# A change to a kernel

A Trainium2 kernel in Tile for eight cores. Each change is traced through the code before it is run; then its result is given, and at the end why.

## The inputs

From the reference program:

~~~python
kernel_name = 'mk_macaron_d1_jaxref_r4_bfeb35'
_drawn_inputs = setup_float32
def setup_float32(seed: int=0):
    np.random.seed(seed)
    _w = jnp.asarray
    def _L0_attn_setup():
        import jax, jax.numpy as jnp
        import numpy as np
        B, S, D = (4, 1024, 256)
        H = 16
        HD = D // H
        def feature_map(x):
            return jnp.exp(-jnp.square(x) * 0.5)
        key = jax.random.key(0)
        ks = jax.random.split(key, 9)
        s = 1.0 / np.sqrt(D)
        return {'x': jax.random.normal(ks[0], (B, S, D), dtype=jnp.float32), 'Wq': jax.random.normal(ks[1], (D, D), dtype=jnp.float32) * s, 'bq': jax.random.normal(ks[2], (D,), dtype=jnp.float32) * s, 'Wk': jax.random.normal(ks[3], (D, D), dtype=jnp.float32) * s, 'bk': jax.random.normal(ks[4], (D,), dtype=jnp.float32) * s, 'Wv': jax.random.normal(ks[5], (D, D), dtype=jnp.float32) * s, 'bv': jax.random.normal(ks[6], (D,), dtype=jnp.float32) * s, 'Wo': jax.random.normal(ks[7], (D, D), dtype=jnp.float32) * s, 'bo': jax.random.normal(ks[8], (D,), dtype=jnp.float32) * s}
    _L0_attn_in = _L0_attn_setup()
    def _L0_ffn_setup():
        import jax, jax.numpy as jnp
        import numpy as np
        CAPACITY_FACTOR = 1.25
        key = jax.random.key(0)
        k1, k2, k3, k4 = jax.random.split(key, 4)
        B, T, D, F, E = (4, 1024, 256, 1024, 8)
        s = 0.02
        return {'x': jax.random.normal(k1, (B, T, D), dtype=jnp.float32), 'wg': jax.random.normal(k2, (D, E), dtype=jnp.float32) * s, 'W1': jax.random.normal(k3, (E, D, F), dtype=jnp.float32) * s, 'b1': jnp.zeros((E, F), dtype=jnp.float32), 'W2': jax.random.normal(k4, (E, F, D), dtype=jnp.float32) * s, 'b2': jnp.zeros((E, D), dtype=jnp.float32)}
    _L0_ffn_in = _L0_ffn_setup()
    _d = {'L0_attn_x': _L0_attn_in['x'], 'L0_attn_Wq': _L0_attn_in['Wq'], 'L0_attn_bq': _L0_attn_in['bq'], 'L0_attn_Wk': _L0_attn_in['Wk'], 'L0_attn_bk': _L0_attn_in['bk'], 'L0_attn_Wv': _L0_attn_in['Wv'], 'L0_attn_bv': _L0_attn_in['bv'], 'L0_attn_Wo': _L0_attn_in['Wo'], 'L0_attn_bo': _L0_attn_in['bo'], 'L0_ffn_wg': _L0_ffn_in['wg'], 'L0_ffn_W1': _L0_ffn_in['W1'], 'L0_ffn_b1': _L0_ffn_in['b1'], 'L0_ffn_W2': _L0_ffn_in['W2'], 'L0_ffn_b2': _L0_ffn_in['b2']}
    _x0 = _d['L0_attn_x']
    _d['L0_attn_x'] = jax.random.normal(jax.random.fold_in(jax.random.key(0), 1), (8, 512, 256), dtype=_x0.dtype)
    del _x0
    return _d
def setup_float32(seed=0):
    import zlib
    import numpy as np
    out = dict(_drawn_inputs(seed))
    spreads = {'L0_ffn_b1': (0.0, 0.8), 'L0_ffn_b2': (0.0, 0.776)}
    factors = {'L0_attn_bq': 5.461,
     'L0_attn_bk': 5.699,
     'L0_attn_bo': 7.665,
     'L0_ffn_wg': 3.876,
     'L0_ffn_W1': 5.173,
     'L0_ffn_W2': 4.786}
    for name, (base, spread) in spreads.items():
        noise = np.random.default_rng([zlib.crc32(name.encode()), seed]).standard_normal(out[name].shape)
        drawn = base * np.exp(spread * noise) if base else spread * noise
        out[name] = jnp.asarray(drawn.astype(out[name].dtype))
    for name, factor in factors.items():
        out[name] = (out[name] * factor).astype(out[name].dtype)
    return out
def setup_inputs():
    return {k: jnp.asarray(v).astype(jnp.bfloat16) for k, v in setup_float32(0).items()}
~~~

## The kernel

This version passes the check below. Lines that stand in the diff are not repeated here, as marked.

~~~python
from concourse import bass, mybir
from concourse.replica_groups import get_dma_mask_from_physical, logical_to_physical_core_id
from concourse.libnrt import PhysicalAddress
F32 = mybir.dt.float32
BF = mybir.dt.bfloat16
FP = mybir.dt.float16
I32 = mybir.dt.int32
ACT = mybir.ActivationFunctionType
ALU = mybir.AluOpType
AX = mybir.AxisListType
ENG = mybir.EngineType
E, D, F, T, NT, CAP = 8, 256, 1024, 512, 4, 641
W = 512
NB = 3
WF = 160
WG = 256
GROUP = [list(range(8))]
def input_shard_spec():
    return {"L0_attn_x": (("core_a", "core_b", "hbm"), None, None)}
def kernel(tc, ins, outs):
    nc = tc.nc
    x = ins["L0_attn_x"]
    out = outs[0]
    PE, SC, V, G = nc.tensor, nc.scalar, nc.vector, nc.gpsimd
    with (
        tc.sbuf_pool(name="const", bufs=1) as cp,
        tc.sbuf_pool(name="wk", bufs=1) as wk,
        tc.sbuf_pool(name="hp", bufs=2) as hp,
        tc.psum_pool(name="ps", bufs=1) as pp,
        tc.manual_schedule(engines={ENG.PE, ENG.Activation, ENG.DVE, ENG.Pool}),
    ):
        def bank(shape, dt, name):
            return pp.tile(shape, dt, name=name, tag="b", bufs=8)
        def fbank(name):
            return bank([128, W], F32, name)
        pidv = nc.sync.partition_id()
        x_sb = wk.tile([128, NT, D], BF, name="x_sb")
        xin = x[0].rearrange("(t p) d -> p t d", p=128)
        nc.sync.dma_start(out=x_sb[:, 0:2, :], in_=xin[:, 0:2, :])
        SC.dma_start(out=x_sb[:, 2:4, :], in_=xin[:, 2:4, :])
        wg_sb = cp.tile([128, 2, E], BF, name="wg_sb")
        SC.dma_start(out=wg_sb[:], in_=ins["L0_ffn_wg"].rearrange("(p k) e -> p k e", k=2))
        rows = cp.tile([64, 128], BF, name="rows")
# ... lines 44 to 51 stand in the diff
        def load_w1(e):
            src = ins["L0_ffn_W1"][e].rearrange("(p k) f -> p k f", k=2)
            for k in range(2):
                nc.sync.dma_start(out=w1_sb[e][:, k, :], in_=src[:, k, :])
        def load_w2(e):
            src = ins["L0_ffn_W2"][e].rearrange("(f p) d -> p f d", p=128)
            for k in range(2):
                nc.sync.dma_start(out=w2_sb[e][:, 4 * k : 4 * k + 4, :], in_=src[:, 4 * k : 4 * k + 4, :])
        load_w1(0)
        for e in range(E):
            if e + 1 < E:
                load_w1(e + 1)
            load_w2(e)
# ... lines 65 to 87 stand in the diff
        cmat = cp.tile([128, 2, D + 2], BF, name="cmat")
        for k in range(2):
            G.affine_select(out=cmat[:, k, 0:D], in_=cm0[:], pattern=[[1, D]], compare_op=ALU.not_equal,
                            fill=1.0 - 1.0 / D, base=-k, channel_multiplier=-2)
        G.memset(cmat[:, :, D : D + 2], 1.0 / D)
        iota = cp.tile([128, E, W], FP, name="iota")
# ... lines 94 to 103 stand in the diff
        pid = G.partition_id()
        sreg = {"pe": [PE.shape_register(i) for i in range(32)],
                "act": [SC.shape_register(i) for i in range(32)],
                "dve": [V.shape_register(i) for i in range(32)]}
        def bc(ap, shape):
            return ap.to_broadcast(shape)
        def rsqrt(dst, var, scale):
# ... lines 111 to 117 stand in the diff
            eq = wk.tile(SH, F32, name=f"eq{L}")
            V.tensor_tensor(out=eq[:], in0=lg, in1=bc(mx[:], SH), op=ALU.is_ge)
            V.tensor_tensor(out=eq[:], in0=eq[:], in1=bc(desc[:], SH), op=ALU.mult)
            m2 = wk.tile([128, NT, 1], F32, name=f"m2{L}")
            V.tensor_reduce(out=m2[:, :, 0], in_=eq[:], axis=AX.X, op=ALU.max)
            oh = wk.tile(SH, FP, name=f"oh{L}")
            V.tensor_tensor(out=oh[:], in0=bc(desc[:], SH), in1=bc(m2[:], SH), op=ALU.is_equal)
            step = wk.tile(SH, FP, name=f"step{L}")
            V.tensor_tensor(out=step[:], in0=bc(desc[:], SH), in1=bc(m2[:], SH), op=ALU.is_lt)
# ... lines 127 to 141 stand in the diff
            ob = wk.tile([128, NT], F32, name=f"ob{L}")
            V.tensor_reduce(out=ob[:], in_=obase[:], axis=AX.X, op=ALU.add)
            lc = wk.tile(SH, F32, name=f"lc{L}")
            V.tensor_tensor(out=lc[:], in0=lg, in1=bc(mx[:], SH), op=ALU.subtract)
            cnt = wk.tile([1, E], I32, name=f"cnt{L}")
            V.tensor_scalar(out=cnt[:], in0=pr[0:1, 0, :], scalar1=1.0, scalar2=None, op0=ALU.max)
            ohs = wk.tile(SH, F32, name=f"ohs{L}")
            V.tensor_tensor(out=ohs[:], in0=pr[:, 1 : 1 + NT, :], in1=oh[:], op=ALU.mult)
            xw = wk.tile([1, 1], I32, name=f"xw{L}")
            V.tensor_reduce(out=xw[:], in_=pr[0:1, 0, :], axis=AX.X, op=ALU.max)
            rk = wk.tile([128, NT], F32, name=f"rk{L}")
            V.tensor_reduce(out=rk[:], in_=ohs[:], axis=AX.X, op=ALU.add)
# ... lines 154 to 161 stand in the diff
            return R
        def load_counts(R, eng):
            _, vals = nc.values_load_multi_w_load_instructions(
                R["cnt"][:], engines=[eng], min_val=1, max_val=T,
                skip_runtime_bounds_check_because="a count of 512 one-hot rows, raised to at least 1")
            return vals
        def shapes(R, eng, nm):
            vals = load_counts(R, {"pe": ENG.PE, "act": ENG.Activation, "dve": ENG.DVE}[nm])
            for h in range(2):
                g = range(4 * h, 4 * h + 4)
# ... lines 172 to 184 stand in the diff
        def onehot_rest(R, P, scale):
            _, (nmax,) = nc.values_load_multi_w_load_instructions(
                R["xw"][:], engines=[ENG.Pool], min_val=0, max_val=T,
                skip_runtime_bounds_check_because="the largest count of 512 one-hot rows")
            R["nmax"] = nmax
            for lo, hi in ((WF, WG), (WG, W)):
                with tc.If(nmax > lo):
                    G.iota(iota[:, :, lo:hi], pattern=[[W, E], [1, hi - lo]], base=lo - 2048, channel_multiplier=0,
                           allow_small_or_imprecise_dtypes=True)
                    for t in range(NT):
                        kw = dict(scalar2=scale[:, t : t + 1], op1=ALU.mult) if scale is not None else dict(scalar2=None)
                        G.tensor_scalar(out=P[t][:, :, lo:hi], in0=iota[:, :, lo:hi],
                                        scalar1=R["slot"][:, t : t + 1], op0=ALU.is_equal, **kw)
        def counts(R, L):
            oh, ts = R["oh"], R["ts"]
            _, R["start"] = nc.values_load_multi_w_load_instructions(
                R["sti"][:], engines=[ENG.Pool], min_val=0, max_val=T,
                skip_runtime_bounds_check_because="a prefix sum of one-hot counts over 512 rows")
            allc = wk.tile([128, 8, E], F32, name=f"allc{L}")
            with tc.collective(replica_groups=GROUP, shared_outs=[allc[:]], sems=1) as cc:
                (recv,) = cc.sems
                inc = cc.remote_dma_broadcast_einops(allc[:], ts[:, 0, :], remote_sem=recv,
                                                     repeat="R p f -> S p R f")
                cc.wait_inc(recv, inc, acquire=[allc[:]])
            R["allc"] = allc
        def capacity(R, L):
            mc = wk.tile([128, 8, E], F32, name=f"mc{L}")
            G.tensor_tensor(out=mc[:], in0=R["allc"][:], in1=bc(mask8[:], [128, 8, E]), op=ALU.mult)
            for n in (4, 2, 1):
                G.tensor_tensor(out=mc[:, 0:n, :], in0=mc[:, 0:n, :], in1=mc[:, n : 2 * n, :], op=ALU.add)
            sc2 = wk.tile(SH, F32, name=f"sc2{L}")
            G.tensor_tensor(out=sc2[:], in0=R["oh"][:], in1=bc(mc[:, 0:1, :], SH), op=ALU.mult)
            for n in (4, 2, 1):
                G.tensor_tensor(out=sc2[:, :, 0:n], in0=sc2[:, :, 0:n], in1=sc2[:, :, n : 2 * n], op=ALU.add)
            gr = wk.tile([128, NT], F32, name=f"gr{L}")
            G.tensor_tensor(out=gr[:], in0=sc2[:, :, 0], in1=R["rk"][:], op=ALU.add)
            G.tensor_scalar(out=gr[:], in0=gr[:], scalar1=float(CAP), scalar2=0.5, op0=ALU.is_lt, op1=ALU.mult)
            cw = wk.tile([128, NT, 1], FP, name=f"cw{L}")
            G.tensor_tensor(out=cw[:, :, 0], in0=R["sm"][:], in1=gr[:], op=ALU.mult)
            R["cw"] = cw
        def softmax_sum(R, L):
            sc1 = wk.tile(SH, F32, name=f"sc1{L}")
            V.tensor_tensor(out=sc1[:], in0=R["oh"][:], in1=bc(R["ts"][:, 1:2, :], SH), op=ALU.mult)
            cr = wk.tile([128, NT], F32, name=f"cr{L}")
            V.tensor_reduce(out=cr[:], in_=sc1[:], axis=AX.X, op=ALU.add)
            comp = wk.tile([128, NT, 1], FP, name=f"comp{L}")
            V.tensor_tensor(out=comp[:, :, 0], in0=cr[:], in1=R["rk"][:], op=ALU.add)
            R["comp"] = comp
            sm = wk.tile([128, NT], F32, name=f"sm{L}")
            V.tensor_reduce(out=sm[:], in_=R["ex"][:], axis=AX.X, op=ALU.add)
            V.reciprocal(out=sm[:], in_=sm[:])
            R["sm"] = sm
        def row_of(col, name):
            pc = fbank("p" + name)
            for t in range(NT):
                PE.matmul(pc[:, t * 128 : (t + 1) * 128], lhsT=col[:, t, :].to_broadcast([128, 128]), rhs=idf[:],
                          start=True, stop=True, skip_group_check=True)
            r = wk.tile([128, T], FP, name=name, tag=name[:-1])
            SC.copy(out=r[:], in_=pc[:])
            return r
# ... lines 245 to 259 stand in the diff
            hook = lambda *key: hooks.get(key, lambda: None)()
            def gather_mm(e):
                for k in range(2):
                    psx[e, k] = fbank(f"psx{L}_{e}_{k}")
                    for t in range(NT):
                        PE.matmul(psx[e, k][:].shape_from_register(spe[e]), lhsT=xl(t, k),
                                  rhs=P[t][:, e, :].shape_from_register(spe[e]), start=(t == 0), stop=(t == NT - 1))
            def gather_ev(e):
                xg[e] = hp.tile([128, 2, W], BF, name=f"xg{L}_{e}", tag="xg", bufs=3)
                for k in range(2):
                    V.tensor_copy(out=xg[e][:, k, :].shape_from_register(sdv[e]),
                                  in_=psx[e, k][:].shape_from_register(sdv[e]))
            def up(e, pr_):
                if e not in h:
                    h[e] = hp.tile([128, 8, W], BF, name=f"h{L}_{e}", tag="h")
                    h[e, 1] = hp.tile([128, NB, W], FP, name=f"hb{L}_{e}", tag="hb")
                for f in (2 * pr_, 2 * pr_ + 1):
                    ps = fbank(f"psh{L}_{e}_{f}")
                    for k in range(2):
                        PE.matmul(ps[:].shape_from_register(spe[e]), lhsT=w1_sb[e][:, k, f * 128 : (f + 1) * 128],
                                  rhs=xg[e][:, k, :].shape_from_register(spe[e]), start=(k == 0), stop=(k == 1))
                    if f < NB:
                        V.tensor_scalar(out=h[e, 1][:, f, :].shape_from_register(sdv[e]),
                                        in0=ps[:].shape_from_register(sdv[e]), scalar1=b1c(e, f), scalar2=None,
                                        op0=ALU.add)
                    else:
                        SC.activation(out=h[e][:, f, :].shape_from_register(sac[e]),
                                      in_=ps[:].shape_from_register(sac[e]), func=ACT.Gelu, bias=b1c(e, f))
            def up_last(e):
                SC.activation(out=h[e][:, 0:NB, :].shape_from_register(sac4[e]),
                              in_=h[e, 1][:].shape_from_register(sac4[e]), func=ACT.Gelu)
            def down(e, f):
                if f == FO[0]:
                    psy[e] = [fbank(f"psy{L}_{e}_{k}") for k in range(2)]
                for k in range(2):
                    PE.matmul(psy[e][k][:].shape_from_register(spe[e]), lhsT=w2_sb[e][:, f, k::2],
                              rhs=h[e][:, f, :].shape_from_register(spe[e]), start=(f == FO[0]), stop=(f == FO[-1]))
            def down_ev(e):
                for k in range(2):
                    if e == E - 1 and k == 1:
                        SC.activation(out=ysta[:, e, k, :].shape_from_register(sac[e]),
                                      in_=psy[e][k][:].shape_from_register(sac[e]), func=ACT.Identity, bias=b2c(e, k))
                    else:
                        V.tensor_scalar(out=ysta[:, e, k, :].shape_from_register(sdv[e]),
                                        in0=psy[e][k][:].shape_from_register(sdv[e]), scalar1=b2c(e, k), scalar2=None,
                                        op0=ALU.add)
                if e < E - 1:
                    G.tensor_copy(out=yc[:, :, bass.ds(R["start"][e], WF)], in_=ysta[:, e, :, 0:WF])
                if e == E - 2:
                    with tc.If(R["nmax"] > WF):
                        for u in range(E - 1):
                            G.tensor_copy(out=yc[:, :, bass.ds(R["start"][u], W)], in_=ysta[:, u, :, :])
                if e == E - 1:
                    for k in range(2):
# ... lines 314 to 328 stand in the diff
            for e in range(E):
                for i, p in enumerate(PO):
                    if e + 1 < E:
                        up(e + 1, p)
                    down(e, FO[2 * i])
                    down(e, FO[2 * i + 1])
                if e + 1 < E:
                    up_last(e + 1)
                if e + 3 < E:
                    gather_mm(e + 3)
                hook(e, "d")
                down_ev(e)
                if e + 3 < E:
                    gather_ev(e + 3)
                hook(e)
        xT = wk.tile([128, 2, T], BF, name="xT")
        pst = [bank([128, T], BF, f"pst{k}") for k in range(2)]
        for k in range(2):
            for t in range(NT):
                PE.transpose(out=pst[k][:, t * 128 : (t + 1) * 128], in_=x_sb[:, t, k::2], identity=idb[:])
        V.tensor_copy(out=xT[:, 0, :], in_=pst[0][:])
# ... lines 350 to 356 stand in the diff
                PE.matmul(psl[:, NT + 1 + k2, :], lhsT=cmat[:, k, k2:D:2], rhs=wg_sb[:, k, :], start=(k == 0),
                          stop=(k == 1), skip_group_check=True)
        for t in range(NT):
            for k in range(2):
                PE.matmul(psl[:, t, :], lhsT=xT[:, k, t * 128 : (t + 1) * 128], rhs=wg_sb[:, k, :],
                          start=(k == 0), stop=(k == 1), skip_group_check=True)
        st1 = wk.tile([128, NT, 6], F32, name="st1")
        mv1 = wk.tile([128, NT, 2], F32, name="mv1")
        for t in range(NT):
            V.bn_stats(out=st1[:, t, :], in_=x_sb[:, t, :])
        for t in range(NT):
            V.bn_aggr(out=mv1[:, t, :], in_=st1[:, t, :])
        wgs = cp.tile([128, 1, E], F32, name="wgs")
        V.tensor_copy(out=wgs[:, 0, :], in_=psl[:, NT, :])
        lg1 = wk.tile(SH, F32, name="lg1")
        V.tensor_tensor(out=lg1[:], in0=bc(mv1[:, :, 0:1], SH), in1=bc(wgs[:], SH), op=ALU.mult)
        V.tensor_tensor(out=lg1[:], in0=psl[:, 0:NT, :], in1=lg1[:], op=ALU.subtract)
# ... lines 374 to 388 stand in the diff
        for k in range(2):
            PE.transpose(out=psb[:, 64 + 8 * k : 72 + 8 * k], in_=rows2[:, k::2], identity=idb[0:8, 0:8])
        cols = cp.tile([128, 80], F32, name="cols")
# ... lines 392 to 412 stand in the diff
        HT = T // 2
        hs = [slice(0, HT), slice(HT, T)]
        accc = []
        def residual1():
            for i in range(2):
                a = bank([128, 2, HT], F32, f"accc{i}")
                for k2 in range(2):
                    for k in range(2):
# ... lines 421 to 429 stand in the diff
            psc = bank([128, D + 2], F32, f"psc{c}")
            for k in range(2):
                PE.matmul(psc[:], lhsT=yc[:, k, c * 128 : (c + 1) * 128], rhs=cmat[:, k, :], start=(k == 0),
                          stop=(k == 1), skip_group_check=True)
            eng = V.tensor_copy if c % 2 == 0 else SC.copy
            eng(out=ysc[:, c, :], in_=psc[:])
        sq = [hp.tile([128, 2, HT], BF, name=f"sqx{i}", tag="sq") for i in range(2)]
        rb = [hp.tile([128, 1, HT], F32, name=f"rb{i}", tag="rb") for i in range(2)]
        xn2 = [hp.tile([128, 2, HT], FP, name=f"xn2{i}", tag="xn2") for i in range(2)]
        s4 = [hp.tile([128, 4, HT], FP, name=f"s4{i}", tag="s4") for i in range(2)]
# ... lines 440 to 479 stand in the diff
        def a_co(i):
            pco[i] = bank([128, 2, HT], F32, f"pco{i}")
            for m in range(2):
# ... lines 483 to 495 stand in the diff
        junk = wk.tile([128, NT, D], BF, name="junk")
        def ln3(i):
            if i == 0:
                psl2[0] = bank([128, NT, E], F32, "psl2")
            for t in (2 * i, 2 * i + 1):
                for k in range(2):
                    PE.matmul(psl2[0][:, t, :], lhsT=x3b[:, k, t * 128 : (t + 1) * 128], rhs=wgc[:, k, :],
                              start=(k == 0), stop=(k == 1), skip_group_check=True)
            for t in (2 * i, 2 * i + 1):
                pcs[t] = bank([128, D], F32, f"pcs{t}")
                for k in range(2):
                    PE.matmul(pcs[t][:], lhsT=x3b[:, k, t * 128 : (t + 1) * 128], rhs=cmat[:, k, 0:D],
                              start=(k == 0), stop=(k == 1), skip_group_check=True)
        def ln3_sq(i):
            for t in (2 * i, 2 * i + 1):
                SC.activation(out=junk[:, t, :], in_=pcs[t][:], func=ACT.Square, accum_out=ssq[:, t : t + 1])
        def ln3_ev(i):
# ... lines 513 to 535 stand in the diff
                PE.matmul(pmean[:, t : t + 1], lhsT=R1["PT"][:, c, t * 128 : (t + 1) * 128], rhs=ysc[:, c, D : D + 1],
# ... lines 537 to 565 stand in the diff
                a = bank([128, D], F32, f"po{t}")
                for k in range(2):
# ... lines 568 to 576 stand in the diff
            for k in range(2):
                PE.transpose(out=pt[:, k, :], in_=yc[:, k, c * 128 : (c + 1) * 128], identity=idb[:])
            eng = V.tensor_copy if c % 2 == 0 else SC.copy
            eng(out=ys[:, c, :].rearrange("p (a k) -> p k a", k=2), in_=pt[:])
        fin = [wk.tile([128, D], BF, name=f"fin{t}") for t in range(NT)]
        every = [wk.tile([128, E, W], BF, name=f"every{t}", tag=f"P{t}") for t in range(NT)]
        for t in range(NT):
            for c in range(NT):
                PE.matmul(po[t][:], lhsT=R2["PT"][:, c, t * 128 : (t + 1) * 128], rhs=ys[:, c, :], start=False,
                          stop=(c == NT - 1), skip_group_check=True)
            if t % 2 == 0:
                V.tensor_scalar(out=fin[t][:], in0=po[t][:], scalar1=mean2[:, t, :], scalar2=None, op0=ALU.add)
            else:
                SC.activation(out=fin[t][:], in_=po[t][:], func=ACT.Identity, bias=mean2[:, t, :])
        with tc.collective(replica_groups=GROUP, shared_outs=[v[:, :, 0:D] for v in every], sems=NT) as cc:
            for arm in tc.SwitchCoreId([ENG.Pool], n=128):
                r = arm.logical % 8
                first = arm.logical - r
                phys = [logical_to_physical_core_id(first + i, arm.node_id_4) for i in range(8)]
                dst = PhysicalAddress.from_phys(phys[0])
                masks = [get_dma_mask_from_physical(p, phys[0]) for p in phys]
                for t in range(NT):
                    cc.remote_dma(every[t][:, r, 0:D], fin[t][:], remote_sem=cc.sems[t], pid=dst.pnc,
                                  routing_id=dst.rid, dma_engine_mask=masks[r])
                if r == 0:
                    for t in range(NT):
                        cc.wait_inc(cc.sems[t], sum(bin(m).count("1") for m in masks), acquire=[every[t][:, :, 0:D]])
        with tc.If(pidv == 0):
            for t in range(NT):
                nc.sync.dma_start(out=out[:, t * 128 : (t + 1) * 128, :].rearrange("r p d -> p r d"),
                                  in_=every[t][:, :, 0:D])
~~~

## The check

Each version is built for the chip and then run in the instruction-level simulator with its race detector on. The run must end, and the outputs must be finite and agree with the reference within bounds. A version can fail by a data race, a semaphore race, a deadlock, NaN or inf, wrong values, a read of memory that it has not written, or a refusal by the build. The simulator fills memory that was never written with NaN and refuses most reads of bytes that still belong to an earlier tile. Tile gives a tile its slot at its first write; tiles of one tag take their slots in the order in which the code first writes them, while other ready work may be reordered; a deadlock over slots is found when the kernel is built. The race detector takes semaphore waits and drains, with what follows from them, as order. Queue order serves between TensorE's matmuls and transposes, except in the row-tile case below; on another engine it does not order a compute instruction's write after an earlier compute instruction's read, whatever the distance. It also counts as data races, when nothing orders them, two engines on one PSUM bank and 32-partition quadrant, reads included; two matmuls from different row tiles of one tiling mode into one bank and quadrant; and two Pool instructions in which different Q7 cores both read or both write the same 16 partitions, the cores being counted from each operand's start partition. A wait on an engine's compute instruction covers its earlier compute instructions. Most reads of SBUF or PSUM bytes last written under another tensor's name are refused, padding included.

## Change 1, to the kernel above

~~~diff
--- before.py
+++ after.py
@@ -44,8 +44,7 @@
         SC.dma_start(out=rows[:], in_=ins["L0_ffn_b1"].rearrange("e (f p) -> (e f) p", p=128))
         rows2 = cp.tile([8, D], BF, name="rows2")
         SC.dma_start(out=rows2[:], in_=ins["L0_ffn_b2"][:, :])
-        rows3 = cp.tile([6, 128], BF, name="rows3")
-        rows4 = cp.tile([1, D], BF, name="rows4")
+        brow = cp.tile([128, 4, D], BF, name="brow")
         w1_sb = [cp.tile([128, 2, F], BF, name=f"w1_{e}") for e in range(E)]
         w2_sb = [cp.tile([128, 8, D], BF, name=f"w2_{e}") for e in range(E)]
         wa = {n: cp.tile([128, 2, D], BF, name="wa_" + n) for n in "qkvo"}
@@ -65,23 +64,24 @@
         for n in "qkv":
             nc.sync.dma_start(out=wa[n][:], in_=ins["L0_attn_W" + n].rearrange("(p k) f -> p k f", k=2))
         nc.sync.dma_start(out=wa["o"][:], in_=ins["L0_attn_Wo"].rearrange("(k p) f -> p k f", p=128))
-        for i, n in enumerate(("q", "k", "v")):
-            nc.sync.dma_start(out=rows3[2 * i : 2 * i + 2, :], in_=ins["L0_attn_b" + n].rearrange("(k p) -> k p", p=128))
-        nc.sync.dma_start(out=rows4[:], in_=ins["L0_attn_bo"].rearrange("(o d) -> o d", o=1))
+        for i, n in enumerate("qkvo"):
+            nc.sync.dma_start(out=brow[0:1, i, :], in_=ins["L0_attn_b" + n].rearrange("(o d) -> o d", o=1))
         SC.preload_act_table_set("natural_log_exp_and_others")
-        ones = cp.tile([128, 128], FP, name="ones")
-        V.memset(ones[:], 1.0)
+        ones2 = cp.tile([128, D], FP, name="ones2")
+        V.memset(ones2[:], 1.0)
+        ones = ones2[:, 0:128]
+        V.memset(brow[:].rearrange("p a b -> p (a b)").bitcast(F32), 0.0)
         cm0 = cp.tile([128, D], BF, name="cm0")
         V.memset(cm0[:], -1.0 / D)
         eps = cp.tile([128, 1], F32, name="eps")
         V.memset(eps[:], 1e-5)
         idf = cp.tile([128, 128], FP, name="idf")
-        G.affine_select(out=idf[:], in_=ones[:], pattern=[[-1, 128]], compare_op=ALU.is_equal,
+        G.affine_select(out=idf[:], in_=ones, pattern=[[-1, 128]], compare_op=ALU.is_equal,
                         fill=0.0, base=0, channel_multiplier=1)
         desc = cp.tile([128, 1, E], F32, name="desc")
         G.iota(desc[:, 0, :], pattern=[[-1, E]], base=E, channel_multiplier=0, allow_small_or_imprecise_dtypes=True)
         tri = cp.tile([128, 128], FP, name="tri")
-        G.affine_select(out=tri[:], in_=ones[:], pattern=[[1, 128]], compare_op=ALU.is_gt,
+        G.affine_select(out=tri[:], in_=ones, pattern=[[1, 128]], compare_op=ALU.is_gt,
                         fill=0.0, base=0, channel_multiplier=-1)
         base_f = cp.tile([128, 1, E], F32, name="base_f")
         G.iota(base_f[:, 0, :], pattern=[[W, E]], base=-2048, channel_multiplier=0, allow_small_or_imprecise_dtypes=True)
@@ -94,10 +94,10 @@
         G.iota(iota[:, :, 0:WF], pattern=[[W, E], [1, WF]], base=-2048, channel_multiplier=0,
                allow_small_or_imprecise_dtypes=True)
         tri8 = cp.tile([128, 8, 8], F32, name="tri8")
-        G.affine_select(out=tri8[:], in_=ones[:, 0:64].rearrange("p (a b) -> p a b", b=8),
+        G.affine_select(out=tri8[:], in_=ones2[:, 0:64].rearrange("p (a b) -> p a b", b=8),
                         pattern=[[1, 8], [-1, 8]], compare_op=ALU.is_gt, fill=0.0, base=0, channel_multiplier=0)
         ysta = wk.tile([128, E, 2, W], BF, name="ysta")
-        G.memset(ysta[:, :, :, 0:WF].bitcast(F32), 0.0)
+        G.memset(ysta[:].bitcast(F32), 0.0)
         idb = cp.tile([128, 128], BF, name="idb")
         V.tensor_copy(out=idb[:], in_=idf[:])
         yc = wk.tile([128, 2, 2 * W], BF, name="yc")
@@ -111,7 +111,7 @@
             SC.activation(out=dst, in_=var, func=ACT.Ln, bias=eps[:], scale=scale)
             SC.activation(out=dst, in_=dst, func=ACT.Exp, scale=-0.5)
         SH = [128, NT, E]
-        def route(lg, L):
+        def route(lg, rstd, L):
             R = {}
             mx = wk.tile([128, NT, 1], F32, name=f"mx{L}")
             V.tensor_reduce(out=mx[:, :, 0], in_=lg, axis=AX.X, op=ALU.max)
@@ -127,15 +127,15 @@
             pr = bank([128, 1 + NT, E], F32, f"pr{L}")
             pst_ = bank([128, 1, E], F32, f"pstep{L}")
             for t in range(NT):
-                PE.matmul(pr[:, 0, :], lhsT=ones[:], rhs=oh[:, t, :], start=(t == 0), stop=(t == NT - 1),
+                PE.matmul(pr[:, 0, :], lhsT=ones, rhs=oh[:, t, :], start=(t == 0), stop=(t == NT - 1),
                           skip_group_check=True)
             for t in range(NT):
                 o = pr[:, 1 + t, :]
                 for u in range(t):
-                    PE.matmul(o, lhsT=ones[:], rhs=oh[:, u, :], start=(u == 0), stop=False, skip_group_check=True)
+                    PE.matmul(o, lhsT=ones, rhs=oh[:, u, :], start=(u == 0), stop=False, skip_group_check=True)
                 PE.matmul(o, lhsT=tri[:], rhs=oh[:, t, :], start=(t == 0), stop=True, skip_group_check=True)
             for t in range(NT):
-                PE.matmul(pst_[:, 0, :], lhsT=ones[:], rhs=step[:, t, :], start=(t == 0), stop=(t == NT - 1),
+                PE.matmul(pst_[:, 0, :], lhsT=ones, rhs=step[:, t, :], start=(t == 0), stop=(t == NT - 1),
                           skip_group_check=True)
             obase = wk.tile(SH, F32, name=f"obase{L}")
             V.tensor_tensor(out=obase[:], in0=oh[:], in1=bc(base_f[:], SH), op=ALU.mult)
@@ -154,8 +154,9 @@
             slot = wk.tile([128, NT], F32, name=f"slot{L}")
             sti = wk.tile([1, E], I32, name=f"sti{L}")
             ts = wk.tile([128, 2, E], F32, name=f"ts{L}")
+            V.tensor_tensor(out=lc[:], in0=lc[:], in1=bc(rstd[:].unsqueeze(2), SH), op=ALU.mult)
+            V.tensor_tensor(out=slot[:], in0=rk[:], in1=ob[:], op=ALU.add)
             V.tensor_copy(out=ts[:, 0, :], in_=pr[:, 0, :])
-            V.tensor_tensor(out=slot[:], in0=rk[:], in1=ob[:], op=ALU.add)
             V.tensor_copy(out=sti[:], in_=pst_[0:1, 0, :])
             V.tensor_copy(out=ts[:, 1, :], in_=pst_[:, 0, :])
             R.update(oh=oh, slot=slot, rk=rk, lg=lg, mx=mx, lc=lc, cnt=cnt, xw=xw, sti=sti, ts=ts)
@@ -172,13 +173,12 @@
                 eng.move_shape([sreg[nm][i] for i in g], [[(1, vals[i])] for i in g])
                 if nm == "act":
                     eng.move_shape([sreg[nm][8 + i] for i in g], [[(1, vals[i]), (W, NB)] for i in g])
-        def softmax_terms(R, rstd, L):
-            V.tensor_tensor(out=R["lc"][:], in0=R["lc"][:], in1=bc(rstd[:].unsqueeze(2), SH), op=ALU.mult)
+        def softmax_terms(R, L):
             R["ex"] = wk.tile(SH, F32, name=f"ex{L}")
             SC.activation(out=R["ex"][:], in_=R["lc"][:], func=ACT.Exp)
             SC.preload_act_table(ACT.Gelu)
-        def onehot(R, P, scale, es):
-            for t in range(NT):
+        def onehot(R, P, scale, es, ts=range(NT)):
+            for t in ts:
                 kw = dict(scalar2=scale[:, t : t + 1], op1=ALU.mult) if scale is not None else dict(scalar2=None)
                 V.tensor_scalar(out=P[t][:, es, 0:WF], in0=iota[:, es, 0:WF],
                                 scalar1=R["slot"][:, t : t + 1], op0=ALU.is_equal, **kw)
@@ -245,15 +245,16 @@
         def comp_rows(R, L):
             cb = row_of(R["comp"], f"compb{L}")
             R["PT"] = wk.tile([128, NT, T], FP, name=f"PT{L}", tag="PT")
+            eng = V if L == 1 else G
             for c in range(NT):
-                G.tensor_scalar(out=R["PT"][:, c, :], in0=cb[:], scalar1=pcol[:, c : c + 1], scalar2=None,
+                eng.tensor_scalar(out=R["PT"][:, c, :], in0=cb[:], scalar1=pcol[:, c : c + 1], scalar2=None,
                                 op0=ALU.is_equal)
         def cw_rows(R, L):
             R["cwb"] = row_of(R["cw"], f"cwb{L}")
         def weigh(R, cs):
             for c in cs:
                 V.tensor_tensor(out=R["PT"][:, c, :], in0=R["PT"][:, c, :], in1=R["cwb"][:], op=ALU.mult)
-        def experts(R, P, xl, L, hooks):
+        def experts(R, P, scale, xl, L, hooks):
             spe, sdv = sreg["pe"], sreg["dve"]
             sac, sac4 = sreg["act"][0:8], sreg["act"][8:16]
             xg, h, psx, psy = {}, {}, {}, {}
@@ -314,15 +315,21 @@
                         V.tensor_copy(out=yc[:, k, bass.ds(R["last"], W)], in_=ysta[:, e, k, :])
             FO = [4, 5, 3, 6, 7, 0, 1, 2]
             PO = [0, 2, 1, 3]
+            onehot(R, P, scale, slice(0, 2))
+            shapes(R, V, "dve")
             gather_mm(0)
+            gather_mm(1)
+            onehot(R, P, scale, slice(2, 5), (0, 1))
             gather_ev(0)
-            gather_mm(1)
             gather_ev(1)
+            hook("first")
+            onehot(R, P, scale, slice(2, 5), (2, 3))
             for p in PO:
                 up(0, p)
             up_last(0)
             gather_mm(2)
             gather_ev(2)
+            onehot(R, P, scale, slice(5, 8))
             _, (R["last"],) = nc.values_load_multi_w_load_instructions(
                 R["sti"][:, E - 1 : E], engines=[ENG.DVE], min_val=0, max_val=T,
                 skip_runtime_bounds_check_because="a prefix sum of one-hot counts over 512 rows")
@@ -350,7 +357,7 @@
         SC.copy(out=xT[:, 1, :], in_=pst[1][:])
         psl = bank([128, 2 * NT, E], F32, "psl1")
         for k in range(2):
-            PE.matmul(psl[:, NT, :], lhsT=ones[:], rhs=wg_sb[:, k, :], start=(k == 0), stop=(k == 1),
+            PE.matmul(psl[:, NT, :], lhsT=ones, rhs=wg_sb[:, k, :], start=(k == 0), stop=(k == 1),
                       skip_group_check=True)
         for k2 in range(2):
             for k in range(2):
@@ -374,15 +381,16 @@
         wgc = cp.tile([128, 2, E], FP, name="wgc")
         rstd1 = wk.tile([128, NT], F32, name="rstd1")
         rsqrt(rstd1[:], mv1[:, :, 1], 1.0)
-        R1 = route(lg1[:], 1)
-        shapes(R1, PE, "pe")
+        nb1 = wk.tile([128, NT], F32, name="nb1")
+        V.scalar_tensor_tensor(out=nb1[:], in0=mv1[:, :, 0], scalar=-1.0, in1=rstd1[:], op0=ALU.mult, op1=ALU.mult)
         xn1 = wk.tile([128, NT, D], FP, name="xn1")
         for t in range(NT):
-            G.tensor_scalar(out=xn1[:, t, :], in0=x_sb[:, t, :], scalar1=mv1[:, t, 0:1],
-                            scalar2=rstd1[:, t : t + 1], op0=ALU.subtract, op1=ALU.mult)
+            SC.activation(out=xn1[:, t, :], in_=x_sb[:, t, :], func=ACT.Identity, scale=rstd1[:, t : t + 1],
+                          bias=nb1[:, t : t + 1])
+        R1 = route(lg1[:], rstd1, 1)
+        shapes(R1, PE, "pe")
         P1 = [wk.tile([128, E, W], BF, name=f"P1_{t}", tag=f"P{t}") for t in range(NT)]
-        onehot(R1, P1, None, slice(0, 2))
-        softmax_terms(R1, rstd1, 1)
+        softmax_terms(R1, 1)
         shapes(R1, SC, "act")
         psb = bank([128, 80], BF, "psb")
         PE.transpose(out=psb[:, 0:64], in_=rows[:], identity=idb[0:64, 0:64])
@@ -392,21 +400,15 @@
         V.tensor_copy(out=cols[:], in_=psb[:])
         b1c = lambda e, f: cols[:, 8 * e + f : 8 * e + f + 1]
         b2c = lambda e, k: cols[:, 64 + 8 * k + e : 65 + 8 * k + e]
-        onehot(R1, P1, None, slice(2, 8))
-        V.tensor_copy(out=wgc[:], in_=psl[:, NT + 1 : NT + 3, :])
-        softmax_sum(R1, 1)
-        shapes(R1, V, "dve")
         onehot_rest(R1, P1, None)
         mask8 = cp.tile([128, 8, 1], F32, name="mask8")
         G.tensor_copy(out=mask8[:], in_=tri8[:, bass.ds(pid, 1), :].rearrange("p a b -> p b a"))
         pcol = cp.tile([128, NT], F32, name="pcol")
         G.iota(pcol[:], pattern=[[128, NT]], base=0, channel_multiplier=1, allow_small_or_imprecise_dtypes=True)
         counts(R1, 1)
-        capacity(R1, 1)
-        G.memset(ysta[:, :, :, WF:W].bitcast(F32), 0.0)
         bd1 = cp.tile([128, 8, 16], FP, name="bd1")
         bdo = cp.tile([128, 8, 16], FP, name="bdo")
-        G.affine_select(out=bd1[:], in_=ones[:].rearrange("p (a b) -> p a b", b=16), pattern=[[-16, 8], [0, 16]],
+        G.affine_select(out=bd1[:], in_=ones.rearrange("p (a b) -> p a b", b=16), pattern=[[-16, 8], [0, 16]],
                         compare_op=ALU.is_ge, fill=0.0, base=0, channel_multiplier=1)
         G.affine_select(out=bdo[:], in_=bd1[:], pattern=[[16, 8], [0, 16]],
                         compare_op=ALU.is_ge, fill=0.0, base=15, channel_multiplier=-1)
@@ -421,9 +423,11 @@
                         PE.matmul(a[:, k2, :], lhsT=cmat[:, k, k2:D:2], rhs=xT[:, k, hs[i]],
                                   start=(k == 0 and k2 == 0), stop=False, skip_group_check=True)
                 accc.append(a)
-        experts(R1, P1, lambda t, k: xn1[:, t, k::2], 1,
-                {(1,): lambda: comp_rows(R1, 1), (5,): lambda: cw_rows(R1, 1),
-                 (6,): lambda: (weigh(R1, [0, 1]), residual1()), (7, "d"): lambda: weigh(R1, [2, 3])})
+        experts(R1, P1, None, lambda t, k: xn1[:, t, k::2], 1,
+                {("first",): lambda: (softmax_sum(R1, 1), capacity(R1, 1),
+                                      V.tensor_copy(out=wgc[:], in_=psl[:, NT + 1 : NT + 3, :])),
+                 (1,): lambda: comp_rows(R1, 1), (4,): lambda: cw_rows(R1, 1),
+                 (5,): lambda: weigh(R1, [0, 1]), (6,): lambda: (weigh(R1, [2, 3]), residual1())})
         SC.preload_act_table_set("natural_log_exp_and_others")
         ysc = wk.tile([128, NT, D + 2], BF, name="ysc")
         for c in range(NT):
@@ -440,40 +444,36 @@
         vb = [hp.tile([128, 2, HT], BF, name=f"vb{i}", tag="vb") for i in range(2)]
         eqk = [hp.tile([128, 2, HT], FP, name=f"eqk{i}", tag="eqk") for i in range(2)]
         qv = [hp.tile([128, 2, HT], BF, name=f"qv{i}", tag="qv") for i in range(2)]
-        pqk, pvc, pco, pvar = {}, {}, {}, {}
+        pq, pco, pvar = {}, {}, {}
         x3b = wk.tile([128, 2, T], BF, name="x3b")
-        cols2 = cp.tile([128, 10], F32, name="cols2")
-        bac = lambda i, m: cols2[:, 2 * i + m : 2 * i + m + 1]
-        boc = lambda k: cols2[:, 6 + 2 * k : 7 + 2 * k]
-        def a_accc(i):
-            for k in range(2):
+        def a_accc(i, ks=(0, 1)):
+            for k in ks:
                 for c in range(NT):
                     PE.matmul(accc[i][:, k, :], lhsT=ysc[:, c, k:D:2], rhs=R1["PT"][:, c, hs[i]], start=False,
                               stop=(c == NT - 1), skip_group_check=True)
+        def a_sq(i):
             SC.activation(out=sq[i][:], in_=accc[i][:], func=ACT.Square)
         def a_var(i):
             pvar[i] = bank([128, HT], F32, f"pvar{i}")
             for k in range(2):
-                PE.matmul(pvar[i][:], lhsT=ones[:], rhs=sq[i][:, k, :], start=(k == 0), stop=(k == 1))
+                PE.matmul(pvar[i][:], lhsT=ones, rhs=sq[i][:, k, :], start=(k == 0), stop=(k == 1))
             rsqrt(rb[i][:, 0, :], pvar[i][:], 1.0 / D)
             V.tensor_tensor(out=xn2[i][:], in0=accc[i][:], in1=bc(rb[i][:], [128, 2, HT]), op=ALU.mult)
-        def a_qk(i):
-            for j, n in enumerate("qk"):
-                ps = bank([128, 2, HT], F32, f"p{n}{i}")
+        def a_bias(i):
+            for j in range(3):
+                pq[i, j] = bank([128, 2, HT], F32, f"pqkv{j}{i}")
                 for m in range(2):
-                    for k in range(2):
-                        PE.matmul(ps[:, m, :], lhsT=wa[n][:, k, m * 128 : (m + 1) * 128],
-                                  rhs=xn2[i][:, k, :], start=(k == 0), stop=(k == 1), skip_group_check=True)
-                for m in range(2):
-                    SC.activation(out=s4[i][:, 2 * j + m, :], in_=ps[:, m, :], func=ACT.Square, bias=bac(j, m))
+                    PE.matmul(pq[i, j][:, m, :], lhsT=brow[:, j, m * 128 : (m + 1) * 128], rhs=ones2[:],
+                              start=(m == 0), stop=False, skip_group_check=True)
+        def a_proj(i, j):
+            for m in range(2):
+                for k in range(2):
+                    PE.matmul(pq[i, j][:, m, :], lhsT=wa["qkv"[j]][:, k, m * 128 : (m + 1) * 128],
+                              rhs=xn2[i][:, k, :], start=False, stop=(k == 1), skip_group_check=True)
+            if j < 2:
+                SC.activation(out=s4[i][:, 2 * j : 2 * j + 2, :], in_=pq[i, j][:], func=ACT.Square)
         def a_v(i):
-            pvc[i] = bank([128, 2, HT], F32, f"pvc{i}")
-            for m in range(2):
-                for k in range(2):
-                    PE.matmul(pvc[i][:, m, :], lhsT=wa["v"][:, k, m * 128 : (m + 1) * 128], rhs=xn2[i][:, k, :],
-                              start=(k == 0), stop=(k == 1), skip_group_check=True)
-            for m in range(2):
-                V.tensor_scalar(out=vb[i][:, m, :], in0=pvc[i][:, m, :], scalar1=bac(2, m), scalar2=None, op0=ALU.add)
+            V.tensor_copy(out=vb[i][:], in_=pq[i, 2][:])
         def a_exp(i):
             V.tensor_tensor(out=s4[i][:, 0:2, :], in0=s4[i][:, 0:2, :], in1=s4[i][:, 2:4, :], op=ALU.add)
             SC.activation(out=eqk[i][:], in_=s4[i][:, 0:2, :], func=ACT.Exp, scale=-0.5)
@@ -483,13 +483,16 @@
                 PE.matmul(pco[i][:, m, :], lhsT=bdo[:].rearrange("p a b -> p (a b)"), rhs=eqk[i][:, m, :],
                           start=True, stop=True, skip_group_check=True)
             V.tensor_tensor(out=qv[i][:], in0=pco[i][:], in1=vb[i][:], op=ALU.mult)
+        def a_bo(i):
+            for k in range(2):
+                PE.matmul(accc[i][:, k, :], lhsT=brow[:, 3, k::2], rhs=ones2[:], start=False, stop=False,
+                          skip_group_check=True)
         def a_wo(i):
             for k in range(2):
                 for m in range(2):
                     PE.matmul(accc[i][:, k, :], lhsT=wa["o"][:, m, k::2], rhs=qv[i][:, m, :], start=False,
                               stop=(m == 1), skip_group_check=True)
-            V.tensor_scalar(out=x3b[:, 0, hs[i]], in0=accc[i][:, 0, :], scalar1=boc(0), scalar2=None, op0=ALU.add)
-            SC.activation(out=x3b[:, 1, hs[i]], in_=accc[i][:, 1, :], func=ACT.Identity, bias=boc(1))
+            (V.tensor_copy if i == 0 else SC.copy)(out=x3b[:, :, hs[i]], in_=accc[i][:])
         psl2 = {}
         pcs = {}
         ssq = wk.tile([128, NT], F32, name="ssq")
@@ -513,23 +516,28 @@
             for t in (2 * i, 2 * i + 1):
                 SC.copy(out=x3c[:, t, :], in_=pcs[t][:])
         a_accc(0)
-        a_accc(1)
+        a_sq(0)
+        a_accc(1, [0])
         a_var(0)
-        psb2 = bank([128, 10], BF, "psb2")
-        PE.transpose(out=psb2[:, 0:6], in_=rows3[:], identity=idb[0:6, 0:6])
-        for k in range(2):
-            PE.transpose(out=psb2[:, 6 + 2 * k : 7 + 2 * k], in_=rows4[:, k::2], identity=idb[0:1, 0:1])
-        V.tensor_copy(out=cols2[:, 0:7], in_=psb2[:, 0:7])
-        V.tensor_copy(out=cols2[:, 8:9], in_=psb2[:, 8:9])
+        a_accc(1, [1])
+        a_sq(1)
+        a_bias(0)
         a_var(1)
-        a_qk(0)
+        a_proj(0, 0)
+        a_proj(0, 1)
+        a_proj(0, 2)
+        a_exp(0)
         a_v(0)
-        a_exp(0)
-        a_qk(1)
+        a_bo(0)
+        a_bias(1)
+        a_proj(1, 0)
+        a_proj(1, 1)
         a_co(0)
+        a_exp(1)
+        a_proj(1, 2)
         a_v(1)
-        a_exp(1)
         a_wo(0)
+        a_bo(1)
         pmean = bank([128, NT], F32, "pmean")
         for t in range(NT):
             for c in range(NT):
@@ -537,29 +545,23 @@
                           start=(c == 0), stop=(c == NT - 1), skip_group_check=True)
         mean2 = wk.tile([128, NT, 1], F32, name="mean2")
         a_co(1)
+        a_wo(1)
         ln3(0)
         ln3_sq(0)
-        a_wo(1)
         x3c = wk.tile([128, NT, D], BF, name="x3c")
         ln3(1)
         rstd3 = wk.tile([128, NT], F32, name="rstd3")
-        R2 = route(psl2[0][:], 2)
+        R2 = route(psl2[0][:], rstd3, 2)
         ln3_sq(1)
         rsqrt(rstd3[:], ssq[:], 1.0 / D)
         ln3_ev(0)
         ln3_ev(1)
+        softmax_terms(R2, 2)
         shapes(R2, PE, "pe")
+        shapes(R2, SC, "act")
         P2 = [wk.tile([128, E, W], BF, name=f"P2_{t}", tag=f"P{t}") for t in range(NT)]
-        onehot(R2, P2, rstd3, slice(0, 2))
-        softmax_terms(R2, rstd3, 2)
-        shapes(R2, SC, "act")
-        onehot(R2, P2, rstd3, slice(2, 8))
-        softmax_sum(R2, 2)
-        V.tensor_tensor(out=mean2[:, :, 0], in0=pmean[:], in1=mv1[:, :, 0], op=ALU.add)
-        shapes(R2, V, "dve")
         onehot_rest(R2, P2, rstd3)
         counts(R2, 2)
-        capacity(R2, 2)
         po = []
         def residual2():
             for t in range(NT):
@@ -568,9 +570,12 @@
                     PE.matmul(a[:, k::2], lhsT=x3b[:, k, t * 128 : (t + 1) * 128], rhs=idb[:], start=(k == 0), stop=False,
                               skip_group_check=True)
                 po.append(a)
-        experts(R2, P2, lambda t, k: x3c[:, t, k::2], 2,
-                {(1,): lambda: comp_rows(R2, 2), (5,): lambda: cw_rows(R2, 2),
-                 (6,): lambda: (weigh(R2, [0, 1]), residual2()), (7, "d"): lambda: weigh(R2, [2, 3])})
+        experts(R2, P2, rstd3, lambda t, k: x3c[:, t, k::2], 2,
+                {("first",): lambda: (softmax_sum(R2, 2), capacity(R2, 2)),
+                 (0,): lambda: (comp_rows(R2, 2), V.tensor_tensor(out=mean2[:, :, 0], in0=pmean[:], in1=mv1[:, :, 0],
+                                                                  op=ALU.add)),
+                 (2,): lambda: cw_rows(R2, 2), (4,): lambda: weigh(R2, [0]), (5,): lambda: weigh(R2, [1]),
+                 (6,): lambda: (weigh(R2, [2, 3]), residual2())})
         ys = wk.tile([128, NT, D], BF, name="ys")
         for c in range(NT):
             pt = bank([128, 2, 128], BF, f"pt{c}")
~~~

### Trace

1. Hunks in order.
   - 44: `rows3`/`rows4` give way to `brow` [128, 4, 256] BF in pool `cp`.
   - 65: four sync DMAs into `brow[0:1, i, :]`; `ones2` [128, 256] FP with `ones` as its first 128 columns; a DVE memset of all of `brow`.
   - 94: `tri8` reads `ones2`; the first `ysta` memset now covers the whole tile.
   - 111, 127, 154: `route` takes `rstd`, and the multiply of `lc` moves into it.
   - 172: `softmax_terms` loses the multiply; `onehot` takes a range of t.
   - 245: `comp_rows` runs on DVE for L=1, on Pool for L=2; `experts` takes `scale`.
   - 314: one-hots, DVE shapes and hook "first" move into `experts`.
   - 350, 374: `ones` as an access pattern; `xn1` moves from Pool to ScalarE with bias `nb1`.
   - 392, 421: `wgc`, `softmax_sum` and `capacity` move into "first"; the second `ysta` memset goes; `weigh` moves earlier.
   - 440, 483: biases enter through matmuls on `brow`; banks `pq[i, j]`.
   - 513, 537: new order of the attention calls; `route(..., rstd3, 2)`.
   - 568: new hooks for L=2.

2. `brow`. Row 0 is written by `nc.sync.dma_start(out=brow[0:1, i, :], ...)` for i = 0..3. The later line `V.memset(brow[:].rearrange("p a b -> p (a b)").bitcast(F32), 0.0)` covers 128 partitions and 512 fp32 words, all of the tile, row 0 included. Does the memset precede the loads at run time? Dependencies follow the order of the code's accesses. The DMAs are traced first and the memset second, so the write-after-write edge runs from DMA to memset. The memset therefore waits for the four loads and then clears them. No later printed line writes `brow`. Every read in `a_bias` and `a_bo` then gets zeros.

3. Consequence of step 2. `bq` and `bk` carry factors 5.461 and 5.699 over a scale of 1/16, so about 0.35 each, and `bo` about 0.48. Before, `a_qk`, `a_v` and `a_wo` added these values from `cols2`; now `brow[:, j, ...]` against `ones2` adds 0. A shift of about 0.48 per column in the residual stream is finite and large. This is a wrong-value fault, visible at the output.

4. `ones` and `ones2`. The slice has 128 columns, `ones2[:, 0:64]` feeds `tri8`, and `ones.rearrange("p (a b) -> p a b", b=16)` is 8 by 16 = 128. All reads follow `V.memset(ones2[:], 1.0)`, which closes this place.

5. `route` for L=1. The new line `V.tensor_tensor(out=lc[:], in0=lc[:], in1=bc(rstd[:].unsqueeze(2), SH), op=ALU.mult)` reads `rstd1`, shape [128, 4] widened to [128, 4, 8]. `rsqrt(rstd1[:], mv1[:, :, 1], 1.0)` stands several lines above `R1 = route(lg1[:], rstd1, 1)`. The read has its writer.

6. `route` for L=2. The printed sequence is:
   - `rstd3 = wk.tile([128, NT], F32, name="rstd3")`
   - `R2 = route(psl2[0][:], rstd3, 2)`
   - `ln3_sq(1)`
   - `rsqrt(rstd3[:], ssq[:], 1.0 / D)`

   Who writes `rstd3` before the multiply inside `route`? The tile is created on the line directly above the call, so no left-out line can lie between. Inside `route` the name is only an argument, and it is read as `in1`. The first write is the Ln activation of `rsqrt`, traced after `route` has returned. In the old code the multiply sat in `softmax_terms(R2, rstd3, 2)`, below `rsqrt`; the move lifted it above the write.

7. Could scheduling mend step 6? A dependency on a writer exists only for writers earlier in the trace; a later write becomes write-after-read and is placed behind the read. So the multiply cannot be put after `rsqrt`. The tile gets its slot at its first write, so at this read it has none, or its bytes are fresh or belong to another tile. The order of `ssq` confirms it: columns 2 and 3 come from `ln3_sq(1)`, itself after `route`, so a full `rstd3` could not exist there. This is a read of never-written memory on every schedule.

8. `xn1` on ScalarE. `nb1` = -mean * rstd by `V.scalar_tensor_tensor`, with all operands in SBUF starting at partition 0, so no quadrants differ. Identity with per-partition scale and bias gives (x - mean) * rstd. Writers precede both reads, and the values match the old Pool line.

9. `experts` start. `onehot` for experts 0 and 1 and `shapes(R, V, "dve")` precede `gather_mm(0)`, `gather_mm(1)` and the DVE evacuations. Experts 2 to 4 are filled for t = 0, 1 and then t = 2, 3, before `gather_mm(2)`; experts 5 to 7 follow `gather_ev(2)`, and `gather_mm(5)` first comes at e = 2. Each of the eight experts' columns is written once per t, before its gather.

10. Banks there. The allocation runs pst0, pst1, psl1, pr1, pstep1, psb, psx0 twice, psx1 twice: the ninth and tenth reuse pst0 and pst1, which `xT` has drained. The next, the first `psh`, need not have the slot of psl1, whose last reader is the `wgc` copy in hook "first". That hook is traced before `up(0, 0)`, and its other work waits on the collective only through Pool. No cycle is seen.

11. Attention banks. `a_bias` sets `start=(m == 0)`: the first matmul clears the 2 KiB bank's bits, and m = 1 then overwrites its own 256 columns; the `a_proj` matmuls with `start=False` add. The Trainium skill's PSUM page gives this idiom for disjoint columns of one bank. Two `accc` banks plus six `pq` banks make eight; `pco0` comes after `pq[0, 0]` has been squared, so a slot comes free.

12. `capacity` in "first" uses `R["sm"]`, set by `softmax_sum` just ahead of it in the tuple, and `R["allc"]`, set by `counts` before `experts`. For L=2 `comp_rows` on Pool reads the SBUF row from `row_of`, not PSUM, so that operand is legal.

13. Weighing. Two faults are certain on the printed lines: `brow` cleared after its loads, and `rstd3` read in `route` before any write. The cleared biases only show when the outputs are compared. The unwritten read stops the run as soon as the second routing reaches its multiply, so it is met first. The forecast is a failure on a read of never-written memory, with wrong values waiting behind it.

Verdict before the run: it reads memory that it has not written, or goes out of bounds (chance of passing: 2 in 100).

### Result

The version read memory that it had not written, or went out of bounds.

~~~text
concourse.bass_interp.WorkerFailure: Worker process crashed during simulation: 1 (exit code 1), 2 (exit code 1), 3 (exit code 1), 4 (exit code 1), 5 (exit code 1), 6 (exit code 1), 7 (exit code 1), 8 (exit code 1)
Worker 1 raised RuntimeError: Attempt to read data for sbuf tensor rstd3_1279 (id: 134) accessed memory that's uninitialized
(The other workers' errors are in this exception's `raised`, and on stderr.)
~~~

## Trying a fix

Steps 6 and 7 hold: the uninitialized `rstd3_1279` is the `rstd3` that `route` reads in its multiply before `rsqrt` writes it. The repair must supply that write first. Step 2 holds too: the memset of `brow` must precede its four loads, so both orders are mended.

~~~diff
--- before.py
+++ after.py
@@ -65,4 +65,5 @@
             nc.sync.dma_start(out=wa[n][:], in_=ins["L0_attn_W" + n].rearrange("(p k) f -> p k f", k=2))
         nc.sync.dma_start(out=wa["o"][:], in_=ins["L0_attn_Wo"].rearrange("(k p) f -> p k f", p=128))
+        V.memset(brow[:].rearrange("p a b -> p (a b)").bitcast(F32), 0.0)
         for i, n in enumerate("qkvo"):
             nc.sync.dma_start(out=brow[0:1, i, :], in_=ins["L0_attn_b" + n].rearrange("(o d) -> o d", o=1))
@@ -71,5 +72,4 @@
         V.memset(ones2[:], 1.0)
         ones = ones2[:, 0:128]
-        V.memset(brow[:].rearrange("p a b -> p (a b)").bitcast(F32), 0.0)
         cm0 = cp.tile([128, D], BF, name="cm0")
         V.memset(cm0[:], -1.0 / D)
@@ -552,7 +552,7 @@
         ln3(1)
         rstd3 = wk.tile([128, NT], F32, name="rstd3")
-        R2 = route(psl2[0][:], rstd3, 2)
         ln3_sq(1)
         rsqrt(rstd3[:], ssq[:], 1.0 / D)
+        R2 = route(psl2[0][:], rstd3, 2)
         ln3_ev(0)
         ln3_ev(1)
~~~

`rsqrt` now writes all four columns of `rstd3` before `route` multiplies by them, and the loads overwrite row 0 of a cleared `brow`. The ScalarE work moved up needs only `pcs`, so no cycle appears. `pmean`, `psl2`, four `pcs`, `pr2` and `pstep2` fill exactly eight banks. The remaining risk lies in parts the crash hid: the second expert pass, its hooks, the first write of `P2` inside an If, and the values. Chance of passing: 82 in 100.

The patched version passed the check.

The run confirms a complete program with agreeing values; it was not run on a chip. The patch cures the read and adds only the order that it needs: printed `route` uses TensorE and VectorE, and the calls moved above it use ScalarE, so that move changes no engine's own order; the other hunk only puts the `brow` memset before that of `ones2` on VectorE. The four `brow` loads now wait for the memset. No run tested the `brow` hunks alone, so that fault is not proven by a run.

## Why change 1 failed

The check refuses most reads of memory never written, this one included, and a reader gets no edge from a writer traced below it. Before the change `route` did not touch the deviation; `softmax_terms(R2, rstd3, 2)` stood below `rsqrt`. A chip would be harmed too (not run): nothing in the code gives those bytes the reciprocal deviation before the read, so the softmax terms of the second layer would be scaled by stale data.

The trace in hindsight. The forecast was right; steps 6 and 7 decided it. Step 10's list holds: six banks precede the gathers, so `psx` of expert 0 takes the seventh and eighth, and expert 1's the ninth and tenth; the `row_of` banks come only in later hooks. Step 11 is right in its sum, "Two `accc` banks plus six `pq` banks make eight", but incomplete: `pvar0` and `pvar1` also take slots there, and the readers of the first three `pq` banks are traced before `a_bias(1)`, so those slots can come free for the next three.

To carry over. When a helper gains an operand that it reads inside, check at each of its calls that the operand's writer is traced above that read; here the first call was in order and the second was not.
